# A change to a kernel

A Trainium2 kernel in raw Bass. Each change is traced through the code before it is run; then its result is given, and at the end why.

## The inputs

From the reference program:

~~~python
kernel_name = 'mk_cond_resid_d4_seqx_r4_9c0c0f'
~~~

The reference program's inputs, by name, type and shape:

~~~text
x: float32 [32, 64, 512]
itok_B_1_198: int32 [32]
itok_B_0_3: int32 [32]
itok_B_0_6: int32 [32]
itok_Bx257_0_4111: int32 [32, 257]
itok_B_37_3939: int32 [32]
L0_cond_weights: float32 [200, 64, 64]
L1_cond_W_base: float32 [512, 512]
L1_cond_Wt: float32 [512, 512]
L1_cond_A: float32 [4, 16, 512]
L1_cond_B_w: float32 [4, 512, 16]
L1_cond_Wp: float32 [512, 512]
L1_cond_scaling: float32 [4]
L2_cond_W: float32 [512, 512]
L2_cond_A: float32 [8, 16, 512]
L2_cond_Bm: float32 [8, 512, 16]
L2_cond_scalings: float32 [8]
L3_cond_Wq: float32 [512, 512]
L3_cond_Wk: float32 [256, 512]
L3_cond_Wv: float32 [256, 512]
L3_cond_Wo: float32 [512, 512]
L3_cond_q_norm_scale: float32 [64]
L3_cond_k_norm_scale: float32 [64]
L3_cond_k_blocks: float32 [4112, 4, 16, 64]
L3_cond_v_blocks: float32 [4112, 4, 16, 64]
~~~

## The kernel

This version passes the check below. Parts that the changes do not touch are left out, as marked.

~~~python
from contextlib import ExitStack
import numpy as np
import concourse.bass as bass
from concourse import mybir
F32 = mybir.dt.float32
F32R = mybir.dt.float32r
ARENA = 26880
I32 = mybir.dt.int32
U32 = mybir.dt.uint32
ALU = mybir.AluOpType
ACT = mybir.ActivationFunctionType
AX = mybir.AxisListType
NB, T, D, HD = 32, 64, 512, 64
NPAIR = 16
# ... lines 15 to 17 left out
RO = 4
RQ = 3
RS, RP, RT, RW = 4, 4, 4, 4
# ... lines 21 to 31 left out
def _columns(table, widths):
    at = 0
    for name, w in widths:
        table[name] = (at, at + w)
        at += w
    return at
NCF = _columns(CF, [("ident", 128), ("band", 320), ("iotac", 256), ("la", 160), ("lb", 160), ("iota16", 16),
                    ("eps", 1), ("inv", 32), ("t", 1), ("e", 1), ("e64", 1), ("m16", 1), ("val", 1), ("m16b", 1), ("valb", 1)])
# ... lines 40 to 43 left out
def _banks():
# ... lines 45 to 65 left out
    wide = [("f", p) for p in range(NPAIR)]
    for b in range(NB):
        if b + 1 < NB:
            turned += [("kt", b + 1, 0), ("kt", b + 1, 1)]
        turned += [("pt", 4 * b), ("pt", 4 * b + 1)]
        if b % 2 == 1 and b + 1 < NB:
            turned += [("qt", b // 2 + 1)]
        turned += [("pt", 4 * b + 2), ("pt", 4 * b + 3)]
    table, times = {}, [0] * 8
    for key, bank in front:
        table[key] = (bank, times[bank])
        times[bank] += 1
    for banks, uses in (((0, 1), score), ((4, 5, 6, 7), turned), ((2,), outs), ((3,), wide)):
        for i, key in enumerate(uses):
            bank = banks[i % len(banks)]
            table[key] = (bank, times[bank])
            times[bank] += 1
    return table
SEMS = (
    "x1", "u1", "vt", "d12", "u12", "v12", "vu", "z1", "z2", "x3", "kv", "q", "qt", "io", "bw", "kill", "win", "winT",
    "kt", "s", "pt", "pv", "f",
# ... lines 87 to 93 stand in the diff
) + tuple(f"{k}{s}{h}{c}" for k in ("old", "patch") for s in range(RO) for h in range(2) for c in range(2))
def program(nc, X, W0, WB, WT, AT, BT, WP, W2, A2, V2D, WQKV, WO, KV, TBL, CFD, CID, FSD, SCR, SCRQ, out):
    ctx = ExitStack()
    with ctx:
        S = {name: ctx.enter_context(nc.semaphore("s_" + name)) for name in SEMS}
        def sb(name, shape, dt=F32):
            return ctx.enter_context(nc.sbuf_tensor(name, shape, dt))
        psum = [ctx.enter_context(nc.psum_tensor(f"ps{i}", [128, 512], F32)) for i in range(8)]
        PS = _banks()
        def at_(*key):
            return psum[PS[key][0]]
        def bank(*key):
            return S[f"b{PS[key][0]}"]
        def out_of(*key):
            return S[f"b{PS[key][0]}"], PS[key][1] + 1
        cf = sb("cf", [128, NCF])
        ci = sb("ci", [128, NCI], I32)
        fs = sb("fs", [128, NFS])
        def c(name, p0=0, p1=128):
            a, b = CF[name]
            return cf[p0:p1, a:b]
# ... lines 115 to 120 left out
        ident = c("ident")
# ... lines 122 to 125 left out
        KVo = sb("KVo", [128, RO, 4, 512])
        at = sb("at", [128, 4, 64])
# ... lines 128 to 140 left out
        nmx = sb("nmx", [128, 128])
        sm = sb("sm", [128, 128])
# ... lines 143 to 147 left out
        def place(name, where, shape, dt=F32):
            n = int(np.prod(shape[1:]))
            assert where + n <= ARENA, name
            return nc.alloc_sbuf_tensor_at(name, shape, dt, offset=base + 4 * where)
        def halves(name, where, shape):
            n = int(np.prod(shape[1:]))
            return place(name + "h", where, shape, F32R), place(name + "l", where + n, shape, F32R)
        d12 = halves("d12", 0, [128, 4, 512])
        x1 = halves("x1", 4096, [128, 4, 512])
        x3 = halves("x3", 8192, [128, 4, 512])
        wkv = halves("wkv", 12288, [128, 4, 512])
        u1 = halves("u1", 16384, [128, 4, 128])
        u12 = halves("u12", 17408, [128, 4, 128])
        v12 = halves("v12", 18432, [128, 512])
        vu = halves("vu", 19456, [128, 128])
        v2 = halves("v2", 19712, [128, 512])
        zs = place("zs", 20736, [128, 512], F32R)
        z2 = halves("z2", 21248, [128, 512])
        v1T = place("v1T", 22272, [128, 4, 128])
        wq = halves("wq", 22784, [128, 4, 512])
        wor = place("wor", 0, [128, 2, 512])
# ... lines 169 to 175 stand in the diff
        oTd = halves("oT", 13824, [128, 2, 2, 2, 128])
        qraw = [place("qraw" + n, at, [128, 512]) for n, at in zip("abcd", (7680, 15872, 21632, 22144))]
# ... lines 178 to 183 stand in the diff
        wt = x3T[:, :, 1024:1536]
        wp = slot(0)
        wkr = slot(0)
        wqr = slot(2)
        d1r = slot(1)
        d2r = slot(2)
        last = slot(3).rearrange("p a n -> p (a n)")
        w0 = last[:, 0:1024].rearrange("p (a b n) -> p a b n", a=2, b=4)
        u2r = last[:, 1024:1536].rearrange("p (k n) -> p k n", k=4)
        v2r = last[:, 1536:2048]
        def stage(G):
            return x3T[:, G // 2, 512 + (G % 2) * 256:768 + (G % 2) * 256].rearrange("p (a n) -> p a n", n=64)
        tmp = slot(1).rearrange("p a n -> p (a n)")
        tmq = slot(2).rearrange("p a n -> p (a n)")
        E = tmp[0:32, 0:672].rearrange("p (i b) -> p i b", b=32)
        r336 = tmp[0:32, 672:1008]
        w336 = tmp[0:32, 1008:1344]
        CA = tmp[:, 1344:1504]
        CB = tmp[0:32, 1504:1664]
        MA = nc.alloc_sbuf_tensor_at("MA", [128, 672], F32R, offset=cache + 4 * 4096)
        MB = nc.alloc_sbuf_tensor_at("MB", [32, 672], F32R, offset=cache + 4 * 4768)
# ... lines 205 to 217 left out
        tA = small[:, 41:57]
        vA = small[:, 57:73]
        gA = small[:, 73:89]
        tB = small[0:32, 89:105]
        vB = small[0:32, 105:121]
        gB = small[0:32, 121:137]
        VA = sb("VA", [128, 16], F32R)
        ones = sb("ones", [32, 128])
        VB = sb("VB", [32, 16], F32R)
        block = ctx.enter_context(nc.Block())
        PAIRS = range(NPAIR)
        KJ = [("k", p, 8 * (p // 4) + p % 4) for p in PAIRS]
        QJ = [("q", p, 8 * (p // 4) + p % 4 + 4) for p in PAIRS]
        LATE = (12, 13, 14, 15)
        def late_part(b):
            a, part_ = divmod(b - 2, 4)
            return (LATE[a], part_) if 0 <= a < 4 else (None, 0)
        def pair_out(b):
            p, u = divmod(b - 3, 2)
            return (p, u) if 0 <= p < NPAIR else (None, 0)
# ... lines 238 to 243 stand in the diff
        def _(pe):
            mm, tr = nc.tensor.matmul, nc.tensor.transpose
            def empty(*key):
                b, n = PS[key]
                if n:
                    pe.wait_ge(S[f"b{b}"], n)
                return psum[b]
            def three(ps, w, x, start, stop):
                mm(ps, w[1], x[0], start=start, stop=False)
                mm(ps, w[0], x[1], start=False, stop=False)
                return mm(ps, w[0], x[0], start=False, stop=stop)
            def layer0(G):
                pe.wait_ge(S["x"], 16 * (G + 1))
                pe.wait_ge(S["w0"], G + 1)
                for fc in range(4):
                    ps = empty("x1", G, fc)
                    for p in range(4):
                        ins = mm(ps[:, p * 128:(p + 1) * 128], xs[:, p, fc * 128:(fc + 1) * 128], w0[:, G % 2, p, :],
                                 start=True, stop=True)
                    ins.then_inc(S["x1"])
            def factors():
# ... lines 265 to 273 left out
                pe.wait_ge(S["at"], 16)
                ps = empty("u1")
                for i in range(4):
                    for j in range(4):
                        ins = mm(ps[:, i * 64:(i + 1) * 64], wt[:, j, i * 128:(i + 1) * 128], at[:, j, :],
                                 start=(j == 0), stop=(j == 3))
                ins.then_inc(S["u1"])
            def products():
                for j in range(4):
                    pe.wait_ge(S["d12i"], j + 1)
                    for i in range(4):
                        ps = empty("d12", i) if j == 0 else at_("d12", i)
# ... lines 286 to 318 left out
            def ranks_low(G):
                ps = at_("z2", G)
# ... lines 321 to 334 left out
            def first(G, o):
                C = slice(o * 128, o * 128 + 128)
                ps = at_("x3", G, o)
# ... lines 338 to 341 left out
            def second(G, o):
# ... lines 343 to 347 left out
                three(at_("x3", G, o)[:, :], part(v2, ALL, C), part(z2, ALL, ALL), False, True).then_inc(S["x3"])
            def kv(p):
# ... lines 350 to 352 left out
                for k in range(4):
                    if p % 4 == 0:
                        pe.wait_ge(S["x3l"], 4 * G + k + 1)
# ... lines 356 to 363 left out
            def qt(p):
                pe.wait_ge(S[f"ql{p % 2}"], 16 * (p // 2 + 1))
                ps = empty("qt", p)
                for gp in range(2):
                    for h in range(2):
                        o = ps[:, gp * 256:(gp + 1) * 256].rearrange("p (b h t) -> p h b t", b=2, h=2)[:, h]
                        ins = tr(o, ql[:, p % 2, h * 256 + gp * 128:h * 256 + gp * 128 + 128], ident)
                ins.then_inc(S["qt"])
            def index_old():
                pe.wait_ge(S["rows"], 1)
                ps = empty("io")
                for j in range(2):
                    ins = tr(ps[:, j * 32:(j + 1) * 32], rows[:, j * 128:(j + 1) * 128], c("ident", 0, 32)[:, 0:32])
# ... lines 377 to 402 left out
            def index_winT():
                pe.wait_ge(S["wine"], 1)
                i32 = c("ident", 0, 32)[:, 0:32]
                ps = empty("winT")
                for j in range(2):
                    tr(ps[:, j * 32:(j + 1) * 32], wine[:, j * 128:(j + 1) * 128], i32)
                tr(ps[0:64, 64:96], wine[:, 256:320], i32).then_inc(S["winT"])
# ... lines 410 to 416 left out
            for G in range(NG):
# ... lines 418 to 428 left out
                second(G, 0)
                second(G, 1)
                dense(G, 3, beside)
                first(G, 3)
                second(G, 2)
                second(G, 3)
# ... lines 435 to 449 left out
            def keys(b):
                p, h = b // 2, b % 2
                for c_ in range(2):
                    pe.wait_ge(S[f"patch{p % RO}{h}{c_}"], 16 * (p // RO + 1))
                if h == 0:
                    pe.wait_ge(S[f"new{p % 4}"], 16 * (p // 4 + 1))
                for gp in range(2):
                    ps = empty("kt", b, gp)
                    for c_ in range(2):
                        ins = tr(ps[:, c_ * 128:(c_ + 1) * 128], KVo[:, p % RO, h * 2 + c_, gp * 128:(gp + 1) * 128], ident)
                    if h == 0:
                        ins = tr(ps[:, 256:384], KVn[:, p % 4, gp * 128:(gp + 1) * 128], ident)
                    ins.then_inc(S["kt"])
            def scores(j):
                b, gp = j // 2, j % 2
                p, h = b // 2, b % 2
                if j % 4 == 0:
                    pe.wait_ge(*out_of("qt", p))
                pe.wait_ge(*out_of("kt", b, gp))
                ps = (empty("s", 2 * j), empty("s", 2 * j + 1))
                C = slice(gp * 256 + h * 128, gp * 256 + h * 128 + 128)
                for g2, R in enumerate((slice(0, 64), slice(64, 128))):
# ... lines 472 to 483 stand in the diff
                p, h = b // 2, b % 2
# ... lines 485 to 497 stand in the diff
                ps = at_("f", p)
                if k == 0:
                    if p == 0:
                        pe.wait_ge(S["wo"], 2)
                    empty("f", p)
                    for j in range(4):
                        mm(ps[:, j * 128:(j + 1) * 128], x3T[:, j, p * 128:(p + 1) * 128], ident, is_transpose=True,
                           start=(j == 0), stop=False, skip_group_check=True)
                    pe.wait_ge(*out_of("o", 2 * p + 1))
                w = part(oTd, ALL, p % 2, k // 2, k % 2, ALL)
                x = part(wo, ALL, k, ALL)
                for i, j in ((1, 0), (0, 1), (0, 0)):
                    ins = mm(ps[:, :], w[i], x[j], start=False, stop=(k == 3 and i == j), skip_group_check=True)
                if k == 3:
                    ins.then_inc(S["f"])
            qt(0)
            keys(0)
            for b in range(NCYCLE):
                now, past = b < NB, 1 <= b <= NB
                if now:
# ... lines 518 to 538 left out
        def _(act):
            copy = nc.scalar.copy
            def x1c(G):
                for fc in range(4):
                    act.wait_ge(S["x1"], 4 * G + fc + 1)
                    copy(x1[0][:, fc, :], at_("x1", G, fc)[:, :]).then_inc(S["x1h"])
            def square(kind, p, i):
# ... lines 546 to 549 left out
                nc.scalar.square(sq[:, i % 2, 0:w], at_("kv" if kind == "k" else "q", p)[:, 0:w]).then_inc(S["sq"])
            def aside(p):
                act.wait_ge(S["q"], p + 1)
                copy(qraw[p - LATE[0]][:, :], at_("q", p)[:, :]).then_inc(bank("q", p))
            def root(kind, p, i):
                act.wait_ge(S["ssum"], i + 1)
                r = ss[:, i % 4, 0:4 if kind == "k" else 8]
                nc.scalar.activation(r, r, ACT.Sqrt, bias=c("eps")).then_inc(S["root"])
            def new_v(p):
# ... lines 559 to 561 left out
                copy(nt[:, p % 2, 256:512], at_("kv", p)[:, 256:512]).then_inc(bank("kv", p))
            for i in range(4):
                act.wait_ge(S["d12"], i + 1)
                copy(d12[0][:, i, :], at_("d12", i)[:, :]).then_inc(S["d12h"])
            act.wait_ge(S["u12"], 1)
            copy(u12[0][:, :, :].rearrange("p a b -> p (a b)"), at_("u12")[:, :]).then_inc(S["u12h"])
# ... lines 568 to 584 left out
            for G in range(NG):
                for o in range(4):
                    act.wait_ge(S["x3"], 4 * G + o + 1)
                    copy(x3[0][:, o, :], at_("x3", G, o)[:, :])
                    copy(x3T[:, o, G * 512:(G + 1) * 512], at_("x3", G, o)[:, :]).then_inc(bank("x3", G, o))
                for p in range(4 * G, 4 * G + 4):
                    square(*KJ[p])
                    root(*KJ[p])
                    new_v(p)
# ... lines 594 to 605 left out
                root(*QJ[p])
                if p == LATE[0]:
                    split_wo(1)
            square(*QJ[LATE[3]])
            def qtc(p):
                act.wait_ge(S["qt"], p + 1)
                if p >= RQ:
                    act.wait_ge(S["s"], 8 * (p - RQ) + 8)
                copy(qT[:, p % RQ, :], at_("qt", p)[:, :]).then_inc(bank("qt", p))
            def kth(b, gp):
                p, h = b // 2, b % 2
                act.wait_ge(S["kt"], 2 * b + gp + 1)
                if p >= 2:
                    act.wait_ge(S["s"], 8 * (p - 2) + 6 + 2 * gp)
                first, last = ((0, 384), (384, 640))[h]
                copy(ks[:, p % 2, gp, first:last], at_("kt", b, gp)[:, 0:last - first]).then_inc(bank("kt", b, gp))
            def turned_p(m):
                j = m // 2
                act.wait_ge(S["pt"], m + 1)
                if j >= 2:
                    act.wait_ge(S["pv"], j - 1)
# ... lines 627 to 637 stand in the diff
                if b >= 4:
                    act.wait_ge(S["f"], b // 2 - 1)
                copy(oTd[0][:, b // 2 % 2, :, :, b % 2 * 64:b % 2 * 64 + 64],
                     at_("o", b)[:, 0:256].rearrange("p (g h t) -> p g h t", g=2, h=2)).then_inc(S["oth"])
            kth(0, 0)
            kth(0, 1)
            aside(LATE[3])
            root(*QJ[LATE[3]])
            for b in range(NCYCLE):
                now, past = b < NB, 1 <= b <= NB
                if now:
                    exponent(4 * b)
                    exponent(4 * b + 1)
                if past:
                    high_o(b - 1)
                if now:
                    exponent(4 * b + 2)
                    exponent(4 * b + 3)
                if b + 1 < NB:
# ... lines 657 to 663 stand in the diff
                    if p >= 2:
                        act.wait_ge(S[f"out{p % 2}"], 16 * (p // 2))
                    copy(Fo[:, p % 2, :], at_("f", p)[:, :]).then_inc(bank("f", p))
# ... lines 667 to 673 stand in the diff
            steps = [0]
            def mark(ins):
                steps[0] += 1
                ins.then_inc(S["vstep"])
                return steps[0]
            def step(ins):
                dve.wait_ge(S["vstep"], mark(ins))
            def lag(ins):
                n = mark(ins)
                yield
                dve.wait_ge(S["vstep"], n)
            def go(chain, n):
                for _ in range(n):
                    next(chain, None)
            v.memset(nt[:, 0, :], 1.0).then_inc(S["plain"])
            def with_identity(k):
                o1, o2 = (raw[:, k, k * 128:(k + 1) * 128] for raw in (d1r, d2r))
                dve.wait_ge(S[f"wb{k}"], 16)
                v.tensor_tensor(o1, o1, ident, ALU.add)
                dve.wait_ge(S[f"w2{k}"], 16)
                v.tensor_tensor(o2, o2, ident, ALU.add).then_inc(S["d12i"])
# ... lines 695 to 697 left out
            mark(v.tensor_scalar(w0i[:, :], cint("cond"), 64, None, ALU.mult))
# ... lines 699 to 713 left out
            step(v.tensor_scalar(thr[:, :], cint("kvall"), -256.0, BIGC, ALU.add, ALU.mult))
            def blockdiag(G):
# ... lines 716 to 718 left out
                for h in range(2):
                    a = slice(h * 64, h * 64 + 64)
                    idb = c("ident", h * 64, h * 64 + 64)[:, a]
# ... lines 722 to 726 left out
            def x1l(G):
                for fc in range(4):
                    dve.wait_ge(S["x1h"], 4 * G + fc + 1)
                    low_half(x1, (ALL, fc, ALL), at_("x1", G, fc)[:, :]).then_inc(bank("x1", G, fc))
# ... lines 731 to 736 left out
            for n, nm in enumerate(("qs", "ks")):
                s2 = f(nm).rearrange("p (a b) -> p a b", a=2)
                v.tensor_scalar(gg[:, 2 * n, :, :], s2, 1.0, 8.0, ALU.add, ALU.mult)
                v.tensor_scalar(gg[:, 2 * n + 1, 0, :], s2[:, 1, :], 1.0, -8.0, ALU.add, ALU.mult)
                mark(v.tensor_scalar(gg[:, 2 * n + 1, 1, :], s2[:, 0, :], 1.0, 8.0, ALU.add, ALU.mult))
            def angles():
# ... lines 743 to 746 left out
                yield from lag(v.tensor_tensor(ang, kvg.unsqueeze(2).to_broadcast([128, 16, 32]),
                                               c("inv").unsqueeze(1).to_broadcast([128, 16, 32]), ALU.mult))
                A = t1[:, :]
                n_, m_ = idx[:, :], t2[:, :]
                for dst, off in ((sq[:, 0, :], 0.0), (yy[:, :], 0.25)):
                    yield from lag(v.tensor_scalar(n_, A, float(1.0 / TWO_PI), off, ALU.mult, ALU.add))
                    yield from lag(v.tensor_scalar(m_, n_, MAGIC, None, ALU.add))
                    yield from lag(v.tensor_scalar(n_, m_, -MAGIC, None, ALU.add))
                    yield from lag(v.scalar_tensor_tensor(dst, n_, -C1, A, ALU.mult, ALU.add))
                    yield from lag(v.scalar_tensor_tensor(m_, n_, -C2, dst, ALU.mult, ALU.add))
                    yield from lag(v.scalar_tensor_tensor(dst, n_, -C3, m_, ALU.mult, ALU.add))
# ... lines 758 to 760 left out
                v.tensor_copy(nmx[:, 0:1], dst[:, 0:1]).then_inc(S["ang"])
# ... lines 762 to 766 left out
            for i in range(4):
                dve.wait_ge(S["d12h"], i + 1)
                low_half(d12, (ALL, i, ALL), at_("d12", i)[:, :]).then_inc(bank("d12", i))
            dve.wait_ge(S["u12h"], 1)
            v.tensor_tensor(u12[1][:, :, :].rearrange("p a b -> p (a b)"), at_("u12")[:, :],
                            u12[0][:, :, :].rearrange("p a b -> p (a b)"), ALU.subtract).then_inc(bank("u12"))
            x1l(0)
            dve.wait_ge(S["vt"], 1)
            v.tensor_copy(v1T[:, :, :].rearrange("p a (b n) -> p a b n", b=2), twice("vt")).then_inc(bank("vt"))
            dve.wait_ge(S["u1h"], 1)
            u = [t[:, :, :].rearrange("p a (b n) -> p a b n", b=2) for t in u1]
            v.tensor_tensor(u[1], twice("u1"), u[0], ALU.subtract).then_inc(bank("u1"))
            go(chain, 99)
            dve.wait_ge(S["v2r"], 16)
            step(v.tensor_scalar(v2r, v2r, f("s2"), None, ALU.mult))
            step(v.tensor_copy(v2[0][:, :], v2r))
            v.tensor_tensor(v2[1][:, :], v2r, v2[0][:, :], ALU.subtract).then_inc(S["v2c"])
            def scaled_halves(key, cols, t, sem):
                dve.wait_ge(S[key], 1)
                v.tensor_scalar(t1[:, 0:cols], at_(key)[:, 0:cols], f("s1"), None, ALU.mult).then_inc(bank(key))
# ... lines 787 to 790 left out
            def cache_rows():
                dve.wait_ge(S["blk"], 16)
                yield from lag(v.tensor_copy(blkf, blk[:, :]))
                yield from lag(v.scalar_tensor_tensor(r336.rearrange("p (i o) -> p i o", o=16),
                                                      blkf.unsqueeze(2).to_broadcast([32, 21, 16]), 16.0,
                                                      c("iota16", 0, 32).unsqueeze(1).to_broadcast([32, 21, 16]), ALU.mult, ALU.add))
                v.tensor_tensor(E, blkf.unsqueeze(2).to_broadcast([32, 21, 32]),
                                c("ident", 0, 32)[:, 0:32].unsqueeze(1).to_broadcast([32, 21, 32]), ALU.mult).then_inc(S["E"])
                yield from lag(v.tensor_scalar(rows, r336[:, 0:256], oh[:, 0:1], None, ALU.mult))
                for k in range(1, 16):
                    yield from lag(v.scalar_tensor_tensor(rows, r336[:, k:k + 256], oh[:, k:k + 1], rows, ALU.mult, ALU.add))
                v.tensor_copy(kvf, rf).then_inc(S["rows"])
            def writers():
                for P, t_, v_, g_, m16, val in ((128, tA, vA, gA, "m16", "val"), (32, tB, vB, gB, "m16b", "valb")):
# ... lines 805 to 807 left out
                    yield from lag(v.tensor_tensor(v_, v_, g_, ALU.mult))
                    yield from lag(v.tensor_scalar(g_, t_, c(val, 0, P), None, ALU.add))
            def match():
                dve.wait_ge(S["bw"], 1)
                v.tensor_copy(bwA, at_("bw")[:, 0:1])
                v.tensor_copy(bwB, at_("bw")[0:32, 8:9]).then_inc(bank("bw"))
                dve.wait_ge(*out_of("bw"))
                a, b_ = at_("spA"), at_("spB")
                v.tensor_scalar(MA[:, 0:320], a[:, 0:320], bwA, None, ALU.is_equal)
                v.tensor_scalar(MB[:, 0:320], a[0:32, 0:320], bwB, None, ALU.is_equal).then_inc(bank("spA"))
                v.tensor_scalar(MA[:, 320:672], b_[:, 0:352], bwA, None, ALU.is_equal)
                v.tensor_scalar(MB[:, 320:672], b_[0:32, 0:352], bwB, None, ALU.is_equal).then_inc(S["spread"])
                v.scalar_tensor_tensor(CA, b_[:, 192:352], bwA, c("la"), ALU.is_equal, ALU.mult).then_inc(S["spread"])
                v.scalar_tensor_tensor(CB, b_[0:32, 192:352], bwB, c("lb", 0, 32), ALU.is_equal, ALU.mult).then_inc(bank("spB"))
                dve.wait_ge(*out_of("spB"))
                v.tensor_copy(kvf, rf).then_inc(S["cross"])
            def survive():
                dve.wait_ge(S["kill"], 1)
                ps = at_("kill")
                step(v.tensor_scalar(tA, ps[:, 0:16], 0.0, None, ALU.is_equal))
                v.tensor_scalar(tB, ps[0:32, 16:32], 0.0, None, ALU.is_equal).then_inc(bank("kill"))
                dve.wait_ge(*out_of("kill"))
                mark(v.tensor_tensor(tA, tA, vA, ALU.mult))
                step(v.tensor_tensor(tB, tB, vB, ALU.mult))
                v.tensor_tensor(VA[:, :], tA, gA, ALU.mult)
                v.tensor_tensor(VB[:, :], tB, gB, ALU.mult).then_inc(S["alive"])
            def winners():
                yield from lag(v.tensor_scalar(win, w336[:, 0:320], oh[:, 0:1], None, ALU.mult))
                for k in range(1, 16):
                    w = min(320, 336 - k)
                    yield from lag(v.scalar_tensor_tensor(win[:, 0:w], w336[:, k:k + w], oh[:, k:k + 1], win[:, 0:w], ALU.mult,
                                                          ALU.add))
                yield from lag(v.tensor_scalar(wine, win, 0.0, SKIP, ALU.is_equal, ALU.mult))
                v.scalar_tensor_tensor(wine, win, -1.0, wine, ALU.add, ALU.add).then_inc(S["wine"])
            def indices():
                dve.wait_ge(S["winT"], 1)
                ps = at_("winT")
# ... lines 845 to 847 left out
                v.tensor_copy(inw[64:128, :], pr[:, 1, :]).then_inc(bank("winT"))
            def masked_rank(s, G, mk):
                dve.wait_ge(S[s], G + 1)
                v.tensor_tensor(t1[:, :].rearrange("p (b t) -> p b t", b=8),
                                at_(s, G)[:, :].rearrange("p (b t) -> p b t", b=8),
                                mk[:, 8 * G:8 * G + 8].unsqueeze(2).to_broadcast([128, 8, 64]), ALU.mult).then_inc(bank(s, G))
# ... lines 854 to 862 left out
            def scaled(nh, src, r):
                w = nh * 64
                return v.tensor_tensor(yy[:, 0:w].rearrange("p (h d) -> p h d", d=64), src[:, 0:w].rearrange("p (h d) -> p h d", d=64),
                                       r.unsqueeze(2).to_broadcast([128, nh, 64]), ALU.mult)
# ... lines 867 to 871 left out
            def scale(kind, p, i):
# ... lines 873 to 878 left out
                else:
                    scaled(8, at_("q", p), r).then_inc(bank("q", p))
                    dve.wait_ge(*out_of("q", p))
            def rotate_alone(p, i, part_):
                y, o1, o2 = (t[:, :].rearrange("p (h a d) -> p h a d", a=2, d=32) for t in (yy, t1, t2))
                tb = tr_[:, i % RW, :, :, :]
                if part_ == 0:
                    dve.wait_ge(S["tr"], i + 1)
                    v.tensor_tensor(o1, y, tb[:, 0, :, :].unsqueeze(1).to_broadcast([128, 8, 2, 32]), ALU.mult).then_inc(S["straight"])
                if part_ == 1:
                    for a in range(2):
                        ins = v.tensor_tensor(o2[:, :, a, :], y[:, :, 1 - a, :],
                                              tb[:, 1, a, :].unsqueeze(1).to_broadcast([128, 8, 32]), ALU.mult)
                    ins.then_inc(S["crossed"])
                if part_ == 2:
                    add_q(p)
            def rotate_q(kind, p, i):
                dve.wait_ge(S["tr"], i + 1)
                v.tensor_tensor(t1[:, :].rearrange("p (h a d) -> p h a d", a=2, d=32),
                                yy[:, :].rearrange("p (h a d) -> p h a d", a=2, d=32),
                                tr_[:, i % RW, 0, :, :].unsqueeze(1).to_broadcast([128, 8, 2, 32]), ALU.mult).then_inc(S["straight"])
            def add_q(p):
                dve.wait_ge(S["straight"], p + 1)
                dve.wait_ge(S["crossed"], p + 1)
# ... lines 903 to 905 left out
            def key_job(kind, p, i):
                tb = tr_[:, i % RW, :, :, :]
                y = at_("kv", p)[:, 0:256].rearrange("p (h a d) -> p h a d", a=2, d=32)
                t2v = t2[:, 0:256].rearrange("p (h a d) -> p h a d", a=2, d=32)
                reduce(kind, p, i)
                dve.wait_ge(S["tr"], i + 1)
                v.tensor_tensor(t1[:, 0:256].rearrange("p (h a d) -> p h a d", a=2, d=32), y,
                                tb[:, 0, :, :].unsqueeze(1).to_broadcast([128, 4, 2, 32]), ALU.mult)
                v.tensor_tensor(t2v[:, :, 0, :], y[:, :, 1, :], tb[:, 1, 0, :].unsqueeze(1).to_broadcast([128, 4, 32]),
                                ALU.mult)
                v.tensor_tensor(t2v[:, :, 1, :], y[:, :, 0, :], tb[:, 1, 1, :].unsqueeze(1).to_broadcast([128, 4, 32]),
                                ALU.mult).then_inc(S["turned"])
# ... lines 918 to 924 left out
                v.tensor_tensor(nt[:, p % 2, 0:256].rearrange("p (h d) -> p h d", d=64),
                                yy[:, 0:256].rearrange("p (h d) -> p h d", d=64),
                                r.unsqueeze(2).to_broadcast([128, 4, 64]), ALU.mult).then_inc(S["kr"])
# ... lines 928 to 938 left out
            for G in range(NG):
# ... lines 940 to 943 left out
                if G == 2:
                    dve.wait_ge(S["win"], 1)
                    v.tensor_copy(w336, at_("win")[0:32, 0:336]).then_inc(bank("win"))
# ... lines 947 to 951 left out
                if G == 1:
                    dve.wait_ge(S["io"], 1)
                    v.tensor_copy(io[:, :, :].rearrange("p a b -> p (a b)"), at_("io")[:, 0:64]).then_inc(bank("io"))
# ... lines 955 to 977 left out
                z2c(G + 1)
            masked = {}
            def maskb(b):
                at = 64 * (b % 2)
                masked[b] = mark(v.scalar_tensor_tensor(mask[:, b % 2, at:at + 256], c("iotac"), thr[:, b:b + 1],
                                                        c("band")[:, 0:256], ALU.add, ALU.min))
            lows_wo(0)
            reduce(*QJ[LATE[0]])
            lows_wo(1)
            reduce(*QJ[LATE[1]])
            maskb(0)
            reduce(*QJ[LATE[2]])
            dve.wait_ge(S["qt"], 1)
            v.tensor_copy(qT[:, 0, :], at_("qt", 0)[:, :]).then_inc(bank("qt", 0))
            reduce(*QJ[LATE[3]])
            def masked_scores(j):
                if j == 0:
                    dve.wait_ge(S["mask0"], 1)
                if j % 2 == 0:
                    dve.wait_ge(S["vstep"], masked[j // 2])
# ... lines 998 to 1022 stand in the diff
                    masked_scores(2 * b)
                    over_sum(4 * b)
                    over_sum(4 * b + 1)
                    masked_scores(2 * b + 1)
                if past:
                    low_o(b - 1)
                if now:
                    over_sum(4 * b + 2)
                    over_sum(4 * b + 3)
# ... lines 1032 to 1039 stand in the diff
                if job and piece >= 1:
                    rotate_alone(job, QJ[job][2], piece - 1)
        @block.gpsimd
        def _(pool):
            g = nc.gpsimd
            off = bass.IndirectOffsetOnAxis
            def low_x3(G, o):
                pool.wait_ge(*out_of("x3", G, o))
                g.tensor_tensor(x3[1][:, o, :], x3T[:, o, G * 512:(G + 1) * 512], x3[0][:, o, :], ALU.subtract).then_inc(S["x3l"])
            def crossed(kind, p, i):
                y = yy[:, :].rearrange("p (h a d) -> p h a d", a=2, d=32)
                o = t2[:, :].rearrange("p (h a d) -> p h a d", a=2, d=32)
                tb = tr_[:, i % RW, 1, :, :]
                pool.wait_ge(S["tr"], i + 1)
                pool.wait_ge(*out_of("q", p))
                g.tensor_tensor(o[:, :, 0, :], y[:, :, 1, :], tb[:, 0, :].unsqueeze(1).to_broadcast([128, 8, 32]), ALU.mult)
                g.tensor_tensor(o[:, :, 1, :], y[:, :, 0, :], tb[:, 1, :].unsqueeze(1).to_broadcast([128, 8, 32]),
                                ALU.mult).then_inc(S["crossed"])
            def turns(kind, p, i):
                if kind == "q":
                    pool.wait_ge(S["turned"], p + 1)
                elif p >= 4:
                    pool.wait_ge(S["straight"], p - 3)
                    pool.wait_ge(S["crossed"], p - 3)
                for a in range(2):
                    ins = g.tensor_tensor(tr_[:, i % RW, a, :, :], sc[:, 1 - a, 32 * p:32 * p + 32].unsqueeze(1).to_broadcast([128, 2, 32]),
                                          gg[:, (0 if kind == "q" else 2) + a, :, :], ALU.mult)
                ins.then_inc(S["tr"])
# ... lines 1068 to 1080 left out
            def turn_of(n):
                b, i = divmod(n, 4)
                event, count = (("s", 4 * b + 2), ("s", 4 * b + 4), ("kt", 2 * b + 4), ("pt", 4 * b + 4))[i]
                pool.wait_ge(S[event], count)
            def old(p):
                if p >= RO:
                    pool.wait_ge(S["pv"], 4 * (p - RO) + 4)
                for h in range(2):
                    for c_ in range(2):
                        b = 2 * p + h
                        if p >= RO:
                            turn_of(8 * p - 17 + 2 * h + c_)
                        g.indirect_dma_start(KVo[:, p % RO, h * 2 + c_, :], None, KV[:, :],
                                             off(ap=io[:, c_, b:b + 1], axis=0)).then_inc(S[f"old{p % RO}{h}{c_}"], 16)
            pool.wait_ge(S["sincos"], 1)
            for G in range(NG):
# ... lines 1097 to 1116 left out
                for i in range(4):
                    turns(*QJ[4 * G + i])
                    if G < NG - 1:
                        crossed(*QJ[4 * G + i])
            pool.wait_ge(S["kv"], 13)
            g.tensor_copy(mask[:, 0, 256:320], c("band")[:, 256:320])
            g.tensor_copy(mask[:, 1, 0:64], c("band")[:, 256:320]).then_inc(S["mask0"])
            pool.wait_ge(*out_of("winT"))
            pool.wait_ge(S["n0"], 16 * 8)
            pool.wait_ge(S["n1"], 16 * 8)
            for p in PAIRS:
                point = 5 * p - 5
                if p >= RO:
                    old(p)
                    point = 8 * p - 13
                if p:
                    turn_of(point)
                g.indirect_dma_start(KVn[:, p % 4, :], None, SCR[:, :],
                                     off(ap=inw[:, p:p + 1], axis=0)).then_inc(S[f"new{p % 4}"], 16)
                for h in range(2):
                    for c_ in range(2):
                        b = 2 * p + h
                        if p:
                            turn_of(point + (1 + 2 * h + c_ if p < RO else min(1 + 2 * h + c_, 3)))
                        pool.wait_ge(S[f"old{p % RO}{h}{c_}"], 16 * (p // RO + 1))
                        g.indirect_dma_start(KVo[:, p % RO, h * 2 + c_, :], None, SCR[:, :],
                                             off(ap=iw[:, c_, b:b + 1], axis=0),
# ... lines 1144 to 1153 stand in the diff
            d(d1r[:, 0, :], WB[:, 0, :]).then_inc(S["wb0"], 16)
            d(d2r[:, 0, :], W2[:, 0, :]).then_inc(S["w20"], 16)
            d(ident, CFD[:, 0:128]).then_inc(S["id"], 16)
            d(ci[:, :], CID[:, :]).then_inc(S["ci"], 16)
            for k in range(1, 4):
                d(d1r[:, k, :], WB[:, k, :]).then_inc(S[f"wb{k}"], 16)
                d(d2r[:, k, :], W2[:, k, :]).then_inc(S[f"w2{k}"], 16)
            d(cf[:, 128:NCF], CFD[:, 128:NCF]).then_inc(S["cf"], 16)
            d(u2r, A2[:, :, :]).then_inc(S["u2r"], 16)
            d(xs, X[:, 0, :, :]).then_inc(S["x"], 16)
            d(fs[:, :], FSD[:, :]).then_inc(S["fs"], 16)
            d(wp, WP[:, :, :]).then_inc(S["wp"], 16)
            d(bt[:, :, :], BT[:, :, :]).then_inc(S["bt"], 16)
            d(wt, WT[:, :, :]).then_inc(S["wt"], 16)
            d(at[:, :, :], AT[:, :, :]).then_inc(S["at"], 16)
            d(v2r, V2D[:, :]).then_inc(S["v2r"], 16)
            sp.wait_ge(S["vt"], 1)
            d(wkr, WQKV[:, :, 512:1024]).then_inc(S["wkr"], 16)
            sp.wait_ge(S["vu"], 1)
            d(wqr, WQKV[:, :, 0:512]).then_inc(S["wqr"], 16)
            for G in range(NG):
                if G + 1 < NG:
                    sp.wait_ge(S["x1"], 4 * G + 4)
                    d(xs, X[:, G + 1, :, :]).then_inc(S["x"], 16)
                if G == 3:
                    sp.wait_ge(S["x3"], 16)
                    d(wor[:, :, :], WO[:, 0:2, :]).then_inc(S["wor"], 16)
                    for p in range(2):
                        sp.wait_ge(S[f"nq{p}"], 16)
                        d(ql[:, p, :], SCRQ[p * 128:(p + 1) * 128, :]).then_inc(S[f"ql{p}"], 16)
                for p in range(4 * G, 4 * G + 4):
                    sp.wait_ge(S["kr"], p + 1)
                    sp.wait_ge(*out_of("kv", p))
                    d(SCR[p * 128:(p + 1) * 128, :], nt[:, p % 2, :]).then_inc(S[f"n{p % 2}"], 16)
                for p in range(4 * G, min(4 * G + 4, LATE[0])):
                    sp.wait_ge(S["qr"], p + 1)
                    d(SCRQ[p * 128:(p + 1) * 128, :], nq[:, p % 2, :]).then_inc(S[f"nq{p % 2}"], 16)
            def load_q(p):
                if p >= 2:
                    sp.wait_ge(S["qt"], p - 1)
                sp.wait_ge(S[f"nq{p % 2}"], 16 * (p // 2 + 1))
# ... lines 1195 to 1202 stand in the diff
                if p in (1, 3, 5, 7):
                    late = LATE[p // 2]
                    sp.wait_ge(S["qr"], late + 1)
# ... lines 1206 to 1211 stand in the diff
    cf = np.zeros((128, NCF), np.float32)
    ci = np.zeros((128, 2), np.int32)
    p = np.arange(128)
    def put(name, a):
        lo, hi = CF[name]
        cf[:a.shape[0], lo:hi] = a.reshape(a.shape[0], hi - lo)
    put("ident", np.eye(128, dtype=np.float32))
    t, s = (p % 64)[:, None], np.arange(320)[None, :]
    put("band", np.where((s > t) & (s <= t + 256), 0.0, -1e30))
    put("iotac", np.broadcast_to(np.arange(256) * BIGC, (128, 256)))
    m, b = np.divmod(np.arange(160), 32)
    order = b * 5 + m
    later = (order[:, None] > order[None, :]).astype(np.float32)
    put("la", later[:128])
    put("lb", later[128:])
    put("eps", np.full(128, 64e-6))
    put("iota16", np.broadcast_to(np.arange(16.0), (128, 16)))
    half = np.float32(10000.0) ** (np.arange(32, dtype=np.float32) / np.float32(32))
    put("inv", np.broadcast_to((np.float32(1.0) / half).astype(np.float32), (128, 32)))
    put("t", (p % 64).astype(np.float32))
    put("e", (p // 16).astype(np.float32))
    put("e64", (p % 64 // 16).astype(np.float32))
    put("m16", (p // 32 * 16.0))
    put("val", (p % 32 * 64.0 + 1))
# ... lines 1236 to 1240 left out
def _layout(i):
# ... lines 1242 to 1266 left out
    at = np.clip(np.arange(257)[:, None] - 16 + np.arange(21)[None, :], 0, 256)
    tbl = np.ascontiguousarray(tbl[:, at].reshape(NB * 257, 21))
# ... lines 1269 to 1293 left out
def _build(make, arrays):
    nc = make()
    args = {}
    for name, v in arrays.items():
        args[name] = nc.dram_tensor(f"in_{name}", v.shape, mybir.dt.from_np(v.dtype), kind="ExternalInput").ap()
# ... lines 1299 to 1310 left out
~~~

## The check

Each version is built for the chip and then run in the instruction-level simulator with its race detector on. The run must end, and the outputs must be finite and agree with the reference within bounds. A version can fail by a data race, a semaphore race, a deadlock, NaN or inf, wrong values, a read of memory that it has not written, or a refusal by the build. The simulator fills memory that was never written with NaN and refuses most reads of bytes that still belong to an earlier tile. The race detector takes semaphore waits and drains, with what follows from them, as order. Queue order serves between TensorE's matmuls and transposes, except in the row-tile case below; on another engine it does not order a compute instruction's write after an earlier compute instruction's read, whatever the distance. It also counts as data races, when nothing orders them, two engines on one PSUM bank and 32-partition quadrant, reads included; two matmuls from different row tiles of one tiling mode into one bank and quadrant; and two Pool instructions in which different Q7 cores both read or both write the same 16 partitions, the cores being counted from each operand's start partition. A wait on an engine's compute instruction covers its earlier compute instructions. Most reads of SBUF or PSUM bytes last written under another tensor's name are refused, padding included.

## Change 1, to the kernel above

~~~diff
--- before.py
+++ after.py
@@ -87,7 +87,7 @@
     "x1h", "u1h", "d12h", "u12h", "wkvh", "wqh", "sincos", "sq", "root", "woh", "exp", "oth",
     "plain", "vstep", "w0i", "ti", "ones", "w0", "d12i", "v12c", "vuc", "wkv", "wqc", "wo", "v2c", "z1c", "z2c",
     "E", "rows", "cross", "alive", "spread", "wine", "inw", "ang", "ssum", "turned", "straight", "kr", "qr", "norm",
-    "tr", "x3l", "crossed", "pzero", "mask0",
+    "tr", "x3l", "crossed", "vzero", "vz0", "vz1", "vz2", "vz3", "mask0",
     "b0", "b1", "b2", "b3", "b4", "b5", "b6", "b7",
     "ci", "cf", "id", "fs", "x", "stage0", "stage1", "stage2", "stage3", "blk", "wt", "at", "wp", "bt", "u2r", "v2r",
     "wb0", "wb1", "wb2", "wb3", "w20", "w21", "w22", "w23", "wqr", "wkr", "wor", "n0", "n1", "nq0", "nq1", "ql0", "ql1", "out0", "out1", "new0", "new1", "new2", "new3",
@@ -169,7 +169,7 @@
         wo = halves("wo", 1024, [128, 4, 512])
         ql = place("ql", 5120, [128, 2, 512])
         qT = place("qT", 6144, [128, RQ, 512])
-        Pp = place("Pp", 8192, [128, RP, 448])
+        Pp = place("Pp", 8192, [128, 2, 640])
         Sp = place("Sp", 9984, [128, RS, 320])
         Fo = place("Fo", 11264, [128, 2, 512])
         PT = place("PT", 12288, [128, RT, 384])
@@ -178,6 +178,7 @@
         ks = place("ks", 16384, [128, 2, 2, 640])
         KVn = place("KVn", 18944, [128, 4, 512])
         mask = place("mask", 20992, [128, 2, 320])
+        KVz = place("KVz", 22656, [128, 4, 2, 256])
         def slot(i):
             return KVo[:, i, :, :]
         xs = x3T[:, :, 1536:2048]
@@ -238,6 +239,8 @@
         ALL = slice(None)
         def part(t, *ix):
             return tuple(a[ix] for a in t)
+        def own(t, odd):
+            return t.rearrange("p (g e d) -> p g e d", e=2, d=64)[:, :, odd, :]
         def twice(key):
             return at_(key)[:, 0:256].rearrange("p (a n) -> p a n", n=64).unsqueeze(2).to_broadcast([128, 4, 2, 64])
         @block.tensor
@@ -472,12 +475,12 @@
                     mm(ps[g2][:, 0:320], qT[R, p % RQ, C], ks[R, p % 2, gp, h * 320:h * 320 + 320], start=True,
                        stop=True).then_inc(S["s"])
             def turn(j):
-                a = 64 - 64 * (j // 2 % 2)
-                for n in (2 * j, 2 * j + 1):
+                for i in range(2):
+                    n = 2 * j + i
                     pe.wait_ge(S["norm"], n + 1)
                     ps = empty("pt", n)
-                    for c_ in range(3):
-                        ins = tr(ps[:, c_ * 128:(c_ + 1) * 128], Pp[:, n % RP, a + c_ * 128:a + c_ * 128 + 128], ident)
+                    for c_, at in enumerate(((0, 128), (384, 512, 256))[i]):
+                        ins = tr(ps[:, c_ * 128:(c_ + 1) * 128], Pp[:, j % 2, at:at + 128], ident)
                     ins.then_inc(S["pt"])
             def values(j):
                 b, gp = j // 2, j % 2
@@ -485,13 +488,15 @@
                 ps = empty("o", b) if gp == 0 else at_("o", b)
                 for n in (2 * j, 2 * j + 1):
                     pe.wait_ge(*out_of("pt", n))
-                old_v = [KVo[:, p % RO, h * 2 + c_, 256:512] for c_ in range(2)]
-                new_v = [KVn[:, p % 4, 256:512]]
-                for c_, val in enumerate(new_v + old_v if h else old_v + new_v):
+                if j % 4 == 0:
+                    pe.wait_ge(S[f"vz{p % 4}"], 64 * (p // 4 + 1))
+                vals = [KVo[:, p % RO, h * 2 + c_, 256:512] for c_ in range(2)] + [KVz[:, p % 4, h, :]]
+                for c_, val in enumerate(vals):
                     for g2 in range(2):
                         g = 2 * gp + g2
+                        m = 2 * j + (g2 if c_ < 2 else 1)
                         ins = mm(ps[g2 * 64:g2 * 64 + 64, gp * 128:gp * 128 + 128], val[:, g * 64:g * 64 + 64],
-                                 PT[:, (2 * j + g2) % RT, c_ * 128:(c_ + 1) * 128], start=(c_ == 0), stop=(c_ == 2),
+                                 PT[:, m % RT, c_ * 128:(c_ + 1) * 128], start=(c_ == 0), stop=(c_ == 2),
                                  skip_group_check=True)
                 ins.then_inc(S["pv"])
             def final(p, k):
@@ -627,11 +632,7 @@
                 copy(PT[:, m % RT, :], at_("pt", m)[:, 0:384]).then_inc(bank("pt", m))
             def exponent(n):
                 act.wait_ge(*out_of("s", n))
-                if n == 0:
-                    act.wait_ge(S["pzero"], 1)
-                if n >= RP:
-                    act.wait_ge(S["pt"], n - RP + 1)
-                nc.scalar.activation(Pp[:, n % RP, 64:384], Sp[:, n % RS, :], ACT.Exp, bias=nmx[:, n:n + 1],
+                nc.scalar.activation(Sp[:, n % RS, :], Sp[:, n % RS, :], ACT.Exp, bias=nmx[:, n:n + 1],
                                      scale=-1.0, accum_out=sm[:, n:n + 1]).then_inc(S["exp"])
             def high_o(b):
                 act.wait_ge(S["pv"], 2 * b + 2)
@@ -657,7 +658,7 @@
                     kth(b + 1, 0)
                     kth(b + 1, 1)
                 if now:
-                    turned_p(4 * b)
+                    turned_p(4 * b + 1)
                 p, u = pair_out(b)
                 if u == 1:
                     act.wait_ge(S["f"], p + 1)
@@ -667,7 +668,7 @@
                 if b % 2 == 1 and b + 1 < NB:
                     qtc(b // 2 + 1)
                 if now:
-                    turned_p(4 * b + 2)
+                    turned_p(4 * b + 3)
         @block.vector
         def _(dve):
             v = nc.vector
@@ -998,25 +999,36 @@
                 for n in (2 * j, 2 * j + 1):
                     dve.wait_ge(S["s"], n + 1)
                     if n >= RS:
-                        dve.wait_ge(S["exp"], n - RS + 1)
+                        dve.wait_ge(S["norm"], n - RS + 1)
                     v.tensor_tensor_reduce(Sp[:, n % RS, :], at_("s", n)[:, 0:320], mask[:, j // 2 % 2, :],
                                            -0.0625, 3.0e38, ALU.add, ALU.min, nmx[:, n:n + 1]).then_inc(bank("s", n))
-            def turned_odd(j):
-                m = 2 * j + 1
+            def turned_even(j):
+                m = 2 * j
                 dve.wait_ge(S["pt"], m + 1)
                 if j >= 2:
                     dve.wait_ge(S["pv"], j - 1)
-                v.tensor_copy(PT[:, m % RT, :], at_("pt", m)[:, 0:384]).then_inc(bank("pt", m))
+                v.tensor_copy(PT[:, m % RT, 0:256], at_("pt", m)[:, 0:256]).then_inc(bank("pt", m))
             def low_o(b):
                 dve.wait_ge(S["oth"], b + 1)
                 v.tensor_tensor(oTd[1][:, b // 2 % 2, :, :, b % 2 * 64:b % 2 * 64 + 64],
                                 at_("o", b)[:, 0:256].rearrange("p (g h t) -> p g h t", g=2, h=2),
                                 oTd[0][:, b // 2 % 2, :, :, b % 2 * 64:b % 2 * 64 + 64], ALU.subtract).then_inc(bank("o", b))
             def over_sum(n):
+                j, second, h = n // 2, n % 2, n // 4 % 2
                 dve.wait_ge(S["exp"], n + 1)
-                x, r = Pp[:, n % RP, 64:384], sm[:, n:n + 1]
+                x, o, r = Sp[:, n % RS, :], Pp[:, j % 2, :], sm[:, n:n + 1]
                 step(v.reciprocal(r, r))
-                v.tensor_scalar(x, x, r, None, ALU.mult).then_inc(S["norm"])
+                if j >= 2:
+                    dve.wait_ge(S["pt"], 2 * j - 2)
+                if second == h:
+                    ins = v.tensor_scalar(o[:, 320 * h:320 * h + 320], x, r, None, ALU.mult)
+                elif h:
+                    v.tensor_scalar(o[:, 0:256], x[:, 64:320], r, None, ALU.mult)
+                    ins = v.tensor_scalar(o[:, 256:320], x[:, 0:64], r, None, ALU.mult)
+                else:
+                    v.tensor_scalar(o[:, 384:640], x[:, 0:256], r, None, ALU.mult)
+                    ins = v.tensor_scalar(o[:, 320:384], x[:, 256:320], r, None, ALU.mult)
+                ins.then_inc(S["norm"])
             for b in range(NB + 1):
                 now, past = b < NB, b >= 1
                 if now:
@@ -1032,8 +1044,8 @@
                 if b + 1 < NB:
                     maskb(b + 1)
                 if now:
-                    turned_odd(2 * b)
-                    turned_odd(2 * b + 1)
+                    turned_even(2 * b)
+                    turned_even(2 * b + 1)
                 job, piece = late_part(b)
                 if job and piece == 0:
                     scale(*QJ[job])
@@ -1144,10 +1156,7 @@
                                              bounds_check=2047, oob_is_err=False).then_inc(S[f"patch{p % RO}{h}{c_}"], 16)
                 if p == 0:
                     pool.wait_ge(S["q"], 16)
-                    for r in range(RP):
-                        g.memset(Pp[:, r, 0:64], 0.0)
-                        ins = g.memset(Pp[:, r, 384:448], 0.0)
-                    ins.then_inc(S["pzero"])
+                    g.memset(KVz[:, :, :, :], 0.0).then_inc(S["vzero"])
         @block.sync
         def _(sp):
             d = nc.sync.dma_start
@@ -1195,8 +1204,18 @@
                 d(ql[:, p % 2, :], SCRQ[p * 128:(p + 1) * 128, :]).then_inc(S[f"ql{p % 2}"], 16)
             sp.wait_ge(S["wo"], 1)
             d(wor[:, :, :], WO[:, 2:4, :]).then_inc(S["wor"], 16)
-            for p in range(2, 6):
-                load_q(p)
+            def new_values(p):
+                sp.wait_ge(S[f"new{p % 4}"], 16 * (p // 4 + 1))
+                if p >= 4:
+                    sp.wait_ge(S["pv"], 4 * (p - 4) + 4)
+                for h in range(2):
+                    for odd in range(2):
+                        d(own(KVz[64 * odd:64 * odd + 64, p % 4, h, :], odd),
+                          own(KVn[64 * h:64 * h + 64, p % 4, 256:512], odd)).then_inc(S[f"vz{p % 4}"], 16)
+            sp.wait_ge(S["vzero"], 1)
+            for p in range(4):
+                new_values(p)
+                load_q(p + 2)
             for p in PAIRS:
                 sp.wait_ge(*out_of("f", p))
                 d(out[p * 128:(p + 1) * 128, :], Fo[:, p % 2, :]).then_inc(S[f"out{p % 2}"], 16)
@@ -1206,6 +1225,8 @@
                     d(SCRQ[late * 128:(late + 1) * 128, :], nq[:, late % 2, :]).then_inc(S[f"nq{late % 2}"], 16)
                 if p + 6 < NPAIR:
                     load_q(p + 6)
+                if p + 4 < NPAIR:
+                    new_values(p + 4)
             sp.wait_ge(S["out0"], 16 * 8)
             sp.wait_ge(S["out1"], 16 * 8)
 def _constants():
~~~

### Trace

1. Hunks in order.
 - SEMS: `pzero` goes; `vzero`, `vz0..vz3` come.
 - `Pp` becomes [128,2,640] at 8192; new `KVz` [128,4,2,256] at 22656; helper `own`.
 - `turn`: `Pp[:, j % 2]`, two blocks for the even n, three for the odd.
 - `values`: new wait on `vz`; third operand is `KVz` with PT slot 2j+1.
 - ACT: `exponent` works in place in `Sp` and loses two waits; `turned_p` takes odd m.
 - DVE: `masked_scores` waits on `norm`; `turned_even` copies 256 columns; `over_sum` writes `Pp`.
 - Pool: memset of `KVz`. SP: `new_values` fills it by DMA.

2. Space. `Pp` spans 8192 to 9472, below `Sp` at 9984. `KVz` is 2048 words, 22656 to 24704, under ARENA 26880. It begins where `qraw` d ends (22144+512). Its older owners are `v1T` (22272–22784) and `wq` (22784–26880). Could PE still be reading `wq`? Pool does `wait_ge(S["q"], 16)` before the memset; that is the last q product, and a wait on PE covers its earlier instructions, `v1T` readers included. The writers of `wq` precede its PE readers. Closed.

3. Old bytes under `Pp` belong to x3 high. The first write is now `over_sum(0)` on DVE, after `exp` 1 and the DVE wait on `s`, which PE reaches after all x3 products. PE also waited for `x3l`, so Pool's reads are covered. The zero strips that `pzero` guarded are no longer read.

4. Column layout. `kth` puts into ks: old0 at 0:256, new0 at 256:320, new1 at 320:384, old1 at 384:640. Thus x for h=0 is [old 256, new 64], and for h=1 [new 64, old 256].
 - h=0, even n: `o[:, 0:320] = x`, old at 0:256, new at 256:320. Odd n: old to 384:640, new to 320:384.
 - h=1, odd n: `o[:, 320:640] = x`, new at 320:384, old at 384:640. Even n: x[64:320] to 0:256, x[0:64] to 256:320.
 Both layouts agree. The transposes at 0, 128 give even old; 384, 512 give odd old; 256 gives new probabilities, even head in rows 0–63 and odd head in rows 64–127.

5. Does the shared third chunk mix the heads? `m = 2j + 1` for c_=2, with `val[:, g*64:...]`. `own(..., odd)` selects columns g·128 + 64·odd, in rows 64·odd onward, from KVn rows 64h. An even head has V in rows 0–63 and memset zeros in 64–127; an odd head has the reverse. The other head's probabilities meet zeros only. The memset covers all slots, and the DMAs never touch the zero quarters, so they stay zero on every reuse. All 640 `Pp` columns are written before block 256 is read, since that block waits `norm` 2j+2.

6. `Pp` reuse. `over_sum` waits `pt` 2j-2. For j=2 that is 2, both transposes of turn(0); for j=63 it is 124, the end of turn(61). This is the same slot parity, so write-after-read is closed. PE reads 0:256 after `norm` 2j+1 while DVE may write 320:640; these are disjoint. Split writes carry the increment on the second one, and the wait covers the first.

7. `Sp` reuse. The last reader is now DVE's own `over_sum(n-4)`; queue order would not cover it. `wait_ge(S["norm"], n - RS + 1)`: n=4 waits 1, n=127 waits 124, exactly that instruction. Can DVE block itself? `masked_scores(2b+1)` needs at most norm 4b, reached in cycle b-1. ACT's in-place exp waits `out_of("s", n)`, DVE's increment on the score write. `reciprocal` passes through `step` before r is used.

8. PT and banks. DVE writes PT slots 0 and 2, columns 0:256; ACT writes slots 1 and 3, all 384. The reads are c_<2 from 2j+g2 and c_=2 from 2j+1, so the unwritten tail is never read. Both writers wait `pv` j-1, after values(j-2). PE waits `out_of("pt", n)` for both. The bank table is unchanged; each user waits for the prior release, so the swapped evacuators increment in the same sequence.

9. Could the swap close a wait cycle? For odd b below 31, the bank order is kt A, kt B, pt 4b C, pt 4b+1 D, qt A, pt B, pt 4b+3 C. pt(4b+3) needs DVE's `turned_even(2b)`, which follows `over_sum(4b+3)`, `low_o` and `maskb`. `over_sum(4b+2)` needs pt 4b, turn(2b-1) from the previous cycle, no stronger than ACT's removed wait for n=4b+3. PE's exact cycle order is left out, but no printed line forms a cycle.

10. `vz` counts. Four DMAs of 16 make 64 per pair; PE waits 64·(p//4+1): 64 for p=0, 256 for p=12. Partial sums do not matter, since only the full total is waited for, as the Trainium skill's DMA page requires. Refills wait `pv` 4(p-4)+4: 4 for p=4, 48 for p=15, all values of pair p-4. That PE point follows PE's own `vz` wait, so neither slot nor semaphore overlaps rounds.

11. Does Pool refill `KVn` while an SP DMA reads it? Pool's `old(4)` first waits `pv` 4, and `values(0)` waited `vz0` 64, so the DMA has landed. For p=15 `pv` 48 implies `vz3` for pair 11. This also orders SP's `new` wait before the next increment.

12. SP order. The start is new_values(0), load_q(2), up to new_values(3), load_q(5). new_values(0) needs `vzero`, which Pool reaches without later SP work. new3 waits for kt 8, in cycle 2, needing no `vz3`. load_q(5) needs qt(3), about cycle 5; the output of pair 0 is needed by ACT at cycle 8. In the loop, new_values(p+4) follows load_q(p+6), which needs qt(p+4) near cycle 2p+7, and PE wants it near 2p+9: p=0 gives 7 against 9, p=11 gives 29 against 31. Pool's new(p+4) waits on cycle 2p+4. No cycle appears, although the margin is small.

13. Legality. `own` gives [64,2,64] on both sides with partition in dim 0; DMA is SBUF to SBUF. The Pool memset touches SBUF only; DVE reads PSUM and writes SBUF. Semaphores add up to about 152, under the 256 on the core that the Trainium skill's overview states, of which some are reserved. The local name `at` in `turn` stays local.

14. Weighing. No fault was found. The riskiest new access is the SP DMA read of `KVn` against Pool's refill, closed by PE's `vz` wait followed by Pool's `pv` wait; next is SP's lengthened order, which keeps about two cycles of slack. The forecast is a pass, with residual doubt from PE's unprinted cycle order.

Verdict before the run: it passes the check (chance of passing: 84 in 100).

### Result

The version passed the check. It also gave the right result on a Trainium2 chip.

## Why change 1 passed

A near version failed with a data race:

~~~text
RaceCondition: Serialization hazard (Pool instruction with Q7 core 4 writing SBUF partitions 64-79 then Pool instruction with Q7 core 0 writing SBUF partitions 64-79): the earlier instruction is Pool instruction #144 and engine Pool is only synchronized with Pool instructions through #134 when the current instruction issues; two Q7 cores both reading, or both writing, the same 16 SBUF partitions at the same time can corrupt data and hang the Pool engine (seen on trn2 hardware). Make the Pool engine wait for the earlier instruction's completion before it issues the current one.
Earlier instruction:
[cut]
~~~

From that version to this one:

~~~diff
--- before.py
+++ after.py
@@ -241,7 +241,5 @@
             return tuple(a[ix] for a in t)
         def own(t, odd):
-            if len(t.shape) == 2:
-                return t.rearrange("p (g e d) -> p g e d", e=2, d=64)[:, :, odd, :]
-            return t.rearrange("p r h (g e d) -> p (r h g) e d", e=2, d=64)[:, :, odd, :]
+            return t.rearrange("p (g e d) -> p g e d", e=2, d=64)[:, :, odd, :]
         def twice(key):
             return at_(key)[:, 0:256].rearrange("p (a n) -> p a n", n=64).unsqueeze(2).to_broadcast([128, 4, 2, 64])
@@ -491,6 +489,4 @@
                 for n in (2 * j, 2 * j + 1):
                     pe.wait_ge(*out_of("pt", n))
-                if j == 0:
-                    pe.wait_ge(S["vzero"], 1)
                 if j % 4 == 0:
                     pe.wait_ge(S[f"vz{p % 4}"], 64 * (p // 4 + 1))
@@ -1161,7 +1157,5 @@
                 if p == 0:
                     pool.wait_ge(S["q"], 16)
-                    for h in range(2):
-                        ins = g.memset(own(KVz[64 - 64 * h:128 - 64 * h], h), 0.0)
-                    ins.then_inc(S["vzero"])
+                    g.memset(KVz[:, :, :, :], 0.0).then_inc(S["vzero"])
         @block.sync
         def _(sp):
@@ -1219,5 +1213,5 @@
                         d(own(KVz[64 * odd:64 * odd + 64, p % 4, h, :], odd),
                           own(KVn[64 * h:64 * h + 64, p % 4, 256:512], odd)).then_inc(S[f"vz{p % 4}"], 16)
-            sp.wait_ge(S["q"], 16)
+            sp.wait_ge(S["vzero"], 1)
             for p in range(4):
                 new_values(p)
~~~

The easiest place to break was Pool's clearing of `KVz`. The deciding rule comes from the message: two Pool instructions in which different Q7 cores write the same 16 partitions need a wait between them.

In the near version, `own(KVz[64 - 64 * h:128 - 64 * h], h)` makes the `h = 0` memset start at partition 64, so core 0 writes 64-79. An earlier Pool instruction, #144, had core 4 writing 64-79, as an operand starting at 0 does. Pool was synchronized only through #134. The message does not name the pair's lines; #144 is likely one of the full-height writes shortly before, such as the copies into `mask`. `pool.wait_ge(S["q"], 16)` waits on PE and does not cover it.

Here `g.memset(KVz[:, :, :, :], 0.0)` starts at partition 0. Each core keeps the 16 partitions it had in the full-height instructions, so no such pair arises.

This memset also covers the quarters that DMA fills. `sp.wait_ge(S["vzero"], 1)` orders those DMAs after it, where the near version waited only for `q`.

The trace in hindsight. The forecast was right. Steps 4, 5 and 7 carried it: column layout, the shared third chunk, and `Sp` reuse by `norm`. The risk the near run exposes was not examined: step 13 says only that the memset "touches SBUF only" and never counts Q7 cores.

Step 12 is false in "p=11 gives 29 against 31": `if p + 6 < NPAIR` ends `load_q` at p=9, which gives 25 against 27, and at p=11 no `load_q` runs.

Step 9 and the cycle estimates of step 12 rested on PE's left-out order; the pass settles that doubt for a deadlock. The chip also gave the right result.

To carry over. When a Pool memset or copy is narrowed to a partition range that starts above 0, count the Q7 cores from that start and look for a wait after earlier Pool instructions on those partitions. When it is widened over bytes that a DMA fills, check that the DMA waits for it.
